# A change to a kernel

A Trainium2 kernel in raw Bass. Each change is traced through the code before it is run; then its result is given, and at the end why.

## The inputs

The reference program's inputs, by name, type and shape:

~~~text
x: float32 [6250, 256]
src: int32 [100000]
dst: int32 [100000]
edge_attr_128: float32 [100000, 128]
edge_attr_32: float32 [100000, 32]
edge_weight: float32 [100000]
L0_gnn_Wq: float32 [256, 256]
L0_gnn_bq: float32 [256]
L0_gnn_Wk: float32 [256, 256]
L0_gnn_bk: float32 [256]
L0_gnn_Wv: float32 [256, 256]
L0_gnn_bv: float32 [256]
L0_gnn_Wo: float32 [256, 256]
L0_gnn_bo: float32 [256]
L0_gnn_W1: float32 [256, 512]
L0_gnn_b1: float32 [512]
L0_gnn_W2: float32 [512, 256]
L0_gnn_b2: float32 [256]
L0_gnn_bn1_g: float32 [256]
L0_gnn_bn1_b: float32 [256]
L0_gnn_bn2_g: float32 [256]
L0_gnn_bn2_b: float32 [256]
L1_gnn_W_n2m: float32 [128, 256]
L1_gnn_b_n2m: float32 [128]
L1_gnn_W_r2m: float32 [128, 32]
L1_gnn_b_r2m: float32 [128]
L1_gnn_W_lin1: float32 [128, 128]
L1_gnn_W_lin2: float32 [128, 128]
L1_gnn_b_lin2: float32 [128]
L1_gnn_W_m2n: float32 [256, 128]
L2_gnn_Wn: float32 [256, 256]
L2_gnn_bn: float32 [256]
L2_gnn_We: float32 [256, 128]
L2_gnn_be: float32 [256]
L2_gnn_attn: float32 [1, 1, 256]
L3_gnn_W: float32 [256, 256]
L3_gnn_b: float32 [256]
~~~

## The kernel

This version passes the check below. Parts that the changes do not touch are left out, as marked.

~~~python
from contextlib import ExitStack
import numpy as np
import concourse.bass as bass
from concourse import mybir
F32 = mybir.dt.float32
BF16 = mybir.dt.bfloat16
I32 = mybir.dt.int32
ALU = mybir.AluOpType
ACT = mybir.ActivationFunctionType
AX_X = mybir.AxisListType.X
DVE_ENGINE = mybir.EngineType.DVE
PE_ENGINE = mybir.EngineType.PE
SP_ENGINE = mybir.EngineType.SP
P = 128
N_NODES, N_EDGES = 6250, 100000
D = 256
HEADS, HEAD_DIM = 8, 32
# ... lines 18 to 21 left out
N_PAD = NB * P
LAST = N_NODES - (NB - 1) * P
TILES = -(-N_EDGES // P)
GROUPS = -(-TILES // P)
E_PAD = GROUPS * P * P
G = 8
# ... lines 28 to 34 stand in the diff
BIG = 1e30
LN_EPS = BN_EPS = 1e-5
ATT0_SLOPE, ATT2_SLOPE = 0.2, 0.01
CUTOFF = 5.0
ROUNDER = 1.5 * 2.0 ** 23
ROW0 = D + HEADS
ACC_W = D + 2 * HEADS + 1
# ... lines 42 to 48 left out
for _name, _w in (("iota_k", STEPS), ("iota_n", P), ("ident", P), ("tile", GROUPS), ("p_first", 1), ("p_last", 1)):
# ... lines 50 to 72 left out
def build(nc, inp, out):
    top = ExitStack()
    with top:
        carriers = nc.alloc_semaphore("carriers")
        held = []
        def sem(name):
            held.append(nc.alloc_semaphore(name))
            return held[-1]
# ... lines 81 to 84 left out
        def sb(stack, name, shape, dt=F32):
            return stack.enter_context(nc.sbuf_tensor(name, shape, dt))
# ... lines 87 to 94 left out
        banks = top.enter_context(nc.psum_tensor("banks", [P, 8, 512], F32))
# ... lines 96 to 100 left out
        dst_loc = sb(top, "dst_loc", [P, STEPS])
        cutoff = sb(top, "cutoff", [P, STEPS])
        edge_q = sb(top, "edge_q", [P, STEPS])
# ... lines 104 to 106 left out
        same_last = sb(top, "same_last", [P, BATCHES + 1])
# ... lines 108 to 113 left out
        ones = sb(top, "ones", [P, P])
# ... lines 115 to 119 left out
        ident = const_("ident")
        iota_n = const_("iota_n")
        def node_rows(ap, b):
            return ap[bass.ds(b * P, P), :]
        st = ExitStack()
        with st:
# ... lines 126 to 147 left out
            const_in, dst_in, src_in, next_in, wgt_in, x_in = (sem(n) for n in (
                "const_in", "dst_in", "src_in", "next_in", "wgt_in", "x_in"))
            idx_dve = sem("idx_dve")
            sine_done = sem("sine_done")
            picked = sem("picked")
            key_turned = sem("key_turned")
            key_rows = sem("key_rows")
            key_out, key_back, restart_out, goes_on_in = (sem(n) for n in (
                "key_out", "key_back", "restart_out", "goes_on_in"))
            goes_on_ready, goes_on_spread = sem("goes_on_ready"), sem("goes_on_spread")
            restart_ready = sem("restart_ready")
# ... lines 159 to 305 left out
        def node_stage(tag, weights, weight_cols, load_extra, pe_mm, dve_row, act_mid, pool_extra, table, row_w, row_init, extra_alloc):
            st = ExitStack()
            with st:
# ... lines 309 to 315 left out
                steps, root_ready = sem(f"{tag}_coef_steps"), sem(f"{tag}_root")
                h_ready, turned, hT_ready, product, row_ready = (sem(f"{tag}_{n}") for n in (
                    "h_ready", "turned", "hT_ready", "product", "row_ready"))
                mid_product, mid_ready = (sem(f"{tag}_mid_product"), sem(f"{tag}_mid_ready")) if act_mid else (None, None)
                row_taken = sem(f"{tag}_row_taken") if pool_extra else None
                row_free = [sem(f"{tag}_stored{u}") for u in range(2)]
                chain = sem(f"{tag}_chain") if load_extra else None
                S = dict(w=w, h=h, hT=hT, row=row, extra=extra, product=product, row_ready=row_ready, chain=chain, mid_product=mid_product,
                         mid_ready=mid_ready, hT_ready=hT_ready, row_taken=row_taken)
                with nc.Block() as blk:
                    @blk.sync
                    def _(sp):
# ... lines 328 to 330 left out
                        def store(b, u, _):
                            sp.wait_ge(row_ready, ready(b))
                            sp.sem_inc(carriers, 1)
                            sp.dma_start(node_rows(table, b), row[:, u, :]).then_inc(row_free[u], 16)
# ... lines 335 to 345 left out
                    def _(act):
# ... lines 347 to 351 left out
                        nc.scalar.activation(work[:, 3, :], work[:, 2, :], ACT.Sqrt, bias=eps[:, 0:1]).then_inc(root_ready, 1)
                        act.wait_ge(steps, COEF_STEP)
                        def normed(b, u):
                            act.wait_ge(turned, free(b))
                            nc.scalar.activation(h[:, u, :], X[:, bass.ds(b, 1), :].squeeze(1), ACT.Relu,
                                                 bias=nbias[:, bass.ds(b, 1)], scale=rstd[:, bass.ds(b, 1)]).then_inc(h_ready, 1)
# ... lines 358 to 409 left out
        def qkv_row(dve, b, u, S):
            bias, qk = S["extra"]
            row, chain = S["row"], S["chain"]
            v = nc.vector
            v.tensor_tensor(qk[:, u, :], banks[:, 2 + 2 * u, 0:2 * D], bias[:, 0:2 * D], ALU.add).then_inc(chain, 1)
# ... lines 415 to 417 left out
            v.scalar_tensor_tensor(qk[:, u, 0:D], qk[:, u, 0:D], float(HEAD_DIM) ** -0.5, qk[:, u, D:2 * D], ALU.mult, ALU.mult).then_inc(chain, 1)
            dve.wait_ge(chain, 2 * b + 2)
            v.tensor_reduce(row[:, u, D:ROW0], qk[:, u, 0:D].rearrange("p (h c) -> p h c", h=HEADS), AX_X, ALU.add).then_inc(S["row_ready"], 1)
        def keep_scores(pool, b, u, S):
            pool.wait_ge(S["row_ready"], ready(b))
            nc.gpsimd.tensor_copy(scores[:, bass.ds(b, 1), :].squeeze(1), S["row"][:, u, D:ROW0]).then_inc(S["row_taken"], 1)
# ... lines 424 to 438 left out
        def filter_mid(act, b, u, S):
            act.wait_ge(S["mid_product"], ready(b))
            act.wait_ge(S["product"], free(b))
            nc.scalar.activation(S["extra"][:, u, :], banks[:, 2 + u, 0:P], ACT.Identity, bias=col("b_n2m")).then_inc(S["mid_ready"], 1)
# ... lines 443 to 453 left out
        def wn_row(dve, b, u, S):
            vectors, junk = S["extra"]
            row, chain = S["row"], S["chain"]
            nc.vector.tensor_tensor(row[:, u, 0:D], banks[:, 2 + u, 0:D], vectors[:, 0:D], ALU.add).then_inc(chain, 1)
            dve.wait_ge(chain, b + 1)
            nc.vector.scalar_tensor_tensor(junk[:, u, :], row[:, u, 0:D], 1.0, vectors[:, D:2 * D], ALU.mult, ALU.mult,
                                           accum_out=row[:, u, D + 1:D + 2]).then_inc(S["row_ready"], 1)
        gcn_mm = wn_mm
        def gcn_row(dve, b, u, S):
            dve.wait_ge(S["row_taken"], free(b))
            nc.vector.tensor_scalar(S["row"][:, u, :], banks[:, 2 + u, 0:D], dinv[:, bass.ds(b, 1)], None, ALU.mult).then_inc(S["row_ready"], 1)
# ... lines 465 to 471 stand in the diff
                pool.wait_ge(staged, n + 1)
                pool.sem_inc(carriers, 1)
# ... lines 474 to 485 stand in the diff
            return nc.values_load_multi_w_load_instructions(
                step_block[0:1, bass.ds(n * G, G)], engines=[engine], min_val=0, max_val=NB - 1,
                skip_runtime_bounds_check_because="clamped when they were made")[1]
        def summed(j, q):
            return (j + RING) * G + q + 1
        def sum_tile(pe, j, q, onehot, rows, summed_tile, added, width):
            pe.wait_ge(added, j * G + q + 1)
            nc.tensor.matmul(banks[:, 2 + q % 4, 0:width], onehot, rows, start=True, stop=True).then_inc(summed_tile, 1)
        def add_tile(dve, j, q, block, summed_tile, added, width):
            dve.wait_ge(summed_tile, summed(j, q))
            dve.wait_ge(added, j * G + q + 4)
            at = acc[:, bass.ds(block, 1), 0:width].squeeze(1)
            nc.vector.tensor_tensor(at, at, banks[:, 2 + q % 4, 0:width], ALU.add).then_inc(added, 1)
        def softmax_edges(tag, table, row_w, sum_w, heads):
            many = heads > 1
            slope = ATT0_SLOPE if many else ATT2_SLOPE
            GH = G * heads
            ring_w = max(row_w, sum_w)
            st = ExitStack()
            with st:
# ... lines 506 to 511 stand in the diff
                sums = sb(st, f"{tag}_sums", [P, 3, GH])
                leaky = sb(st, f"{tag}_leaky", [P, RING, 3, GH])
                power = sb(st, f"{tag}_power", [P, 2, GH])
                scale_to = sb(st, f"{tag}_scale_to", [P, heads])
                ends = sb(st, f"{tag}_ends", [P, RING, 2, heads])
# ... lines 517 to 544 stand in the diff
                            sp.wait_ge(scan_ready, free(n))
                            sp.sem_inc(carriers, 1)
                            sp.dma_start(restart[:, u, :], restart_line[bass.ds(n * SLOTS, SLOTS + 1)].partition_broadcast(heads)).then_inc(restart_in[u], 16)
                        load(0, 0)
                        with sp.Fori(0, BATCHES // 2) as i:
                            load(2 * i + 1, 1)
                            load(2 * i + 2, 0)
                        sp.wait_ge(restart_in[0], 16 * (BATCHES // 2 + 1))
# ... lines 553 to 558 stand in the diff
                                act.wait_ge(dst_scores, n)
                                nc.scalar.copy(hotT[:, 4 * g:4 * g + 4, :], banks[:, 6, :].rearrange("p (q e) -> p q e", q=4)).then_inc(hotT_ready, 1)
                        def exponent(n, u):
                            act.wait_ge(power_ready, n + 1)
                            if many:
                                to = rows[:, u, :, D:D + 2 * HEADS].rearrange("p t (c h) -> p c t h", c=2)
# ... lines 565 to 573 stand in the diff
                        exponent(0, 0)
                        with act.Fori(0, TURNS) as i:
                            for r in range(RING):
# ... lines 577 to 595 stand in the diff
                                    pe.wait_ge(hotT_ready, n * (G // 4) + q // 4 + 1)
                                last = nc.tensor.matmul(banks[:, 7, DST_AT + q * heads:DST_AT + (q + 1) * heads], hotT[:, q, :],
                                                        scores[:, bass.ds(blocks[q], 1), :].squeeze(1), start=True, stop=True)
                            last.then_inc(dst_scores, 1)
                        def turn_val(n):
                            pe.wait_ge(val_ready, n + 1)
                            for q in range(G):
                                last = nc.tensor.transpose(banks[0:heads, q // 4, (q % 4) * P:(q % 4 + 1) * P], val[:, q * heads:(q + 1) * heads], ident)
                            last.then_inc(val_turned, 1)
                        def turn_max(n):
                            pe.wait_ge(scan_ready, ready(n))
                            for q in range(G):
                                last = nc.tensor.matmul(banks[:, 7, MAX_AT + q * heads:MAX_AT + (q + 1) * heads],
# ... lines 609 to 650 stand in the diff
                        dve.sem_inc(scan_ready, 2)
                        dve.sem_inc(added, 4)
                        v.memset(maxes[:, :], 0.0).then_inc(scan_fwd, 1)
                        v.memset(leaky[:, :, :, :], 0.0)
# ... lines 655 to 675 stand in the diff
                                dve.wait_ge(dst_scores, n + 1)
                                dst = banks[:, 7, DST_AT:DST_AT + GH]
                                v.tensor_tensor(val[:, :].rearrange("p (t h) -> p t h", t=G), rows[:, u, :, D:ROW0],
                                                dst.rearrange("p (t h) -> p t h", t=G), ALU.max).then_inc(val_ready, 1)
                                v.tensor_copy(at_dst[:, :], dst).then_inc(logit_ready, 1)
                            else:
# ... lines 682 to 729 stand in the diff
                            if many:
                                num = acc[:, bass.ds(block, 1), 0:D].squeeze(1).rearrange("p (h c) -> p h c", h=HEADS)
                                den = acc[:, bass.ds(block, 1), D:D + 2 * HEADS].squeeze(1).rearrange("p (c h) -> p c h", c=2)
                                v.tensor_tensor(num, num, scale_to[:, :].unsqueeze(2).broadcast_to([P, HEADS, HEAD_DIM]), ALU.mult)
                                v.tensor_tensor(den, den, scale_to[:, :].unsqueeze(1).broadcast_to([P, 2, HEADS]), ALU.mult).then_inc(scaled, 1)
                            else:
# ... lines 736 to 768 stand in the diff
                rows = sb(st, f"{tag}_rows", [P, RING, G, width])
                stage = sb(st, f"{tag}_stage", [P, RING, G], I32)
                hot = sb(st, f"{tag}_hot", [P, RING, G, P])
                if filtered:
                    loc = sb(st, f"{tag}_loc", [P, RING, 2, G])
                    radial = sb(st, f"{tag}_radial", [P, RING, G, RADIAL])
# ... lines 775 to 783 left out
                gathered = [sem(f"{tag}_gathered{u}") for u in range(RING)]
                staged, hot_ready, summed_tile, added = (sem(f"{tag}_{n}") for n in ("staged", "hot_ready", "summed_tile", "added"))
                if filtered:
                    radial_ready = [sem(f"{tag}_radial_in{u}") for u in range(RING)]
                    edge_ready = [sem(f"{tag}_edge_in{u}") for u in range(RING)]
                    (loc_ready, radial_psum, radialT_ready, filters, filtered_rows, logits, products, w_in, attn_ready,
                     we_attn_psum, we_attn_ready) = (sem(f"{tag}_{n}") for n in (
                         "loc_ready", "radial_psum", "radialT_ready", "filters", "filtered_rows", "logits", "products", "w_in",
                         "attn_ready", "we_attn_psum", "we_attn_ready"))
# ... lines 793 to 799 stand in the diff
                            for to, name in ((wr, "w_r2m"), (br, "b_r2m"), (we, "we")):
                                sp.dma_start(to[:, :], inp[name]).then_inc(w_in, 16)
                            def load(n, u):
                                tiles = nc.values_load_multi_w_load_instructions(
                                    step_tile[0:1, bass.ds(n * G, G)], engines=[SP_ENGINE], min_val=0, max_val=TILES - 1,
                                    skip_runtime_bounds_check_because="clamped when they were made")[1]
# ... lines 806 to 813 left out
                            with sp.Fori(0, TURNS) as i:
                                for r in range(RING):
                                    load(i * RING + r + 1, (r + 1) % RING)
                            for u in range(RING):
                                sp.wait_ge(radial_ready[u], 16 * G * (TURNS + (u == 0)))
                                sp.wait_ge(edge_ready[u], 16 * G * (TURNS + (u == 0)))
                        @blk.scalar
                        def _(act):
# ... lines 822 to 827 left out
                            with act.Fori(0, TURNS) as i:
# ... lines 829 to 831 left out
                    def _(pe):
                        pe.sem_inc(summed_tile, RING * G)
# ... lines 834 to 842 left out
                        def turn_radial(n, u):
                            pe.wait_ge(radial_ready[u], arrived(n, u))
                            for g in range(2):
                                pe.wait_ge(radialT_ready, 2 * n + g)
                                nc.tensor.transpose(banks[:, 6 + g, 0:P], radial[:, u, 4 * g:4 * g + 4, :].rearrange("p q c -> p (q c)"), ident).then_inc(radial_psum, 1)
                        def make_filters(n):
                            for g in range(2):
                                pe.wait_ge(filtered_rows, 2 * n + g)
                                pe.wait_ge(radialT_ready, 2 * n + g + 1)
                                nc.tensor.matmul(banks[:, g, :], ones[0:1, :], br[:, :], start=True, stop=False)
                                nc.tensor.matmul(banks[:, g, :], radialT[:, g, :], wr[:, :], start=False, stop=True).then_inc(filters, 1)
                        def sums_of(j, u, q):
                            if q == 0:
                                if filtered:
                                    pe.wait_ge(filtered_rows, 2 * j + 2)
                                else:
                                    pe.wait_ge(gathered[u], arrived(j, u))
                                pe.wait_ge(hot_ready, j + 1)
                            sum_tile(pe, j, q, hot[:, u, q, :], rows[:, u, q, :], summed_tile, added, width)
# ... lines 862 to 864 left out
                        with pe.Fori(0, TURNS) as i:
                            for r in range(RING):
                                j, u, un = i * RING + r, r, (r + 1) % RING
                                for q in range(G // 2):
                                    sums_of(j, u, q)
                                if filtered:
                                    turn_radial(j + 1, un)
                                    make_filters(j + 1)
                                for q in range(G // 2, G):
                                    sums_of(j, u, q)
                    @blk.vector
                    def _(dve):
                        v = nc.vector
                        dve.sem_inc(added, 4)
                        if filtered:
                            dve.sem_inc(logits, RING)
                            for k in range(2):
                                last = v.tensor_scalar(attn[:, k, :], ones[:, :], col("attn", k), None, ALU.mult)
                            last.then_inc(attn_ready, 1)
                            dve.wait_ge(we_attn_psum, 1)
                            v.tensor_copy(we_attn[:, :], banks[:, 2, 0:EDGE_DIM])
                            v.tensor_copy(be_attn[:, :], banks[:, 2, EDGE_DIM:EDGE_DIM + 1]).then_inc(we_attn_ready, 1)
                            dve.wait_ge(we_attn_ready, 1)
                        def one_hot(n, u):
                            where = dst_loc[:, bass.ds(n * G, G)]
                            if not filtered:
                                v.tensor_tensor(hot[:, u, :, :], iota_n.unsqueeze(1).broadcast_to([P, G, P]),
                                                where.unsqueeze(2).broadcast_to([P, G, P]), ALU.is_equal).then_inc(hot_ready, 1)
                                return
                            v.tensor_copy(loc[:, u, 0, :], where)
                            v.tensor_copy(loc[:, u, 1, :], cutoff[:, bass.ds(n * G, G)]).then_inc(loc_ready, 1)
                            dve.wait_ge(loc_ready, n + 1)
                            for q in range(G):
                                last = v.tensor_scalar(hot[:, u, q, :], iota_n, loc[:, u, 0, q:q + 1], loc[:, u, 1, q:q + 1], ALU.is_equal, ALU.mult)
                            last.then_inc(hot_ready, 1)
                        def filter_batch(n, u):
                            dve.wait_ge(gathered[u], arrived(n, u))
                            for g in range(2):
                                dve.wait_ge(filters, 2 * n + g + 1)
                                to = rows[:, u, 4 * g:4 * g + 4, :]
                                v.tensor_tensor(to, to, banks[:, g, :].rearrange("p (q f) -> p q f", q=4), ALU.mult).then_inc(filtered_rows, 1)
                        def edge_logits(n, u):
                            dve.wait_ge(edge_ready[u], arrived(n, u))
                            v.tensor_tensor(logit_part[:, :, :], edge_in[:, u, :, :], we_attn[:, :].unsqueeze(1).broadcast_to([P, G, EDGE_DIM]), ALU.mult).then_inc(products, 1)
                            dve.wait_ge(products, n + 1)
                            v.tensor_reduce(edge_q[:, bass.ds(n * G, G)], logit_part[:, :, :], AX_X, ALU.add).then_inc(logits, 1)
                        one_hot(0, 0)
# ... lines 912 to 914 left out
                        with dve.Fori(0, TURNS) as i:
                            for r in range(RING):
                                j, u, un = i * RING + r, r, (r + 1) % RING
                                blocks = load_blocks(DVE_ENGINE, j)
                                one_hot(j + 1, un)
                                for q in range(G // 2):
                                    add_tile(dve, j, q, blocks[q], summed_tile, added, width)
                                if filtered:
                                    filter_batch(j + 1, un)
                                    edge_logits(j + 1, un)
                                for q in range(G // 2, G):
                                    add_tile(dve, j, q, blocks[q], summed_tile, added, width)
                        if filtered:
                            dve.wait_ge(logits, BATCHES + 1 + RING)
# ... lines 929 to 950 left out
        def column_root(act, whole, scaling, steps, root_ready):
            act.wait_ge(steps, BN_VAR_STEP)
            nc.scalar.activation(scaling[:, 0, :], whole[:, :, 1], ACT.Sqrt, bias=eps[:, 0:1]).then_inc(root_ready, 1)
# ... lines 954 to 963 left out
        def attention_out(RT, part, whole, scaling):
            st = ExitStack()
            with st:
# ... lines 967 to 975 left out
                w_in, steps, root = sem("ao_w_in"), sem("ao_steps"), sem("ao_root")
                values_in = [sem(f"ao_values_in{u}") for u in range(2)]
                own_part, with_sum, att_ready, turned, attT_ready, h_ready, product, kept = (sem(f"ao_{n}") for n in (
                    "own_part", "with_sum", "att_ready", "turned", "attT_ready", "h_ready", "product", "kept"))
                bn_steps, bn_root = sem("ao_bn_steps"), sem("ao_bn_root")
                DEG_STEP, LAST_STEP = 2, 6
                with nc.Block() as blk:
# ... lines 983 to 991 left out
                    def _(act):
# ... lines 993 to 996 left out
                        nc.scalar.activation(per_node[:, 2, :], degree[:, :], ACT.Sqrt, bias=ones[:, 0:1]).then_inc(root, 1)
                        def normed(b, u):
                            act.wait_ge(product, free(b))
                            nc.scalar.activation(h[:, u, :], X[:, bass.ds(b, 1), :].squeeze(1), ACT.Relu,
                                                 bias=nbias[:, bass.ds(b, 1)], scale=rstd[:, bass.ds(b, 1)]).then_inc(h_ready, 1)
# ... lines 1002 to 1012 left out
                    def _(pe):
# ... lines 1014 to 1022 left out
                        def block(b, u, more):
# ... lines 1024 to 1028 left out
                            for f in range(2):
                                to = banks[:, 2 + u, f * P:(f + 1) * P]
# ... lines 1031 to 1142 left out
        def add_layer0(RT, scaling):
            st = ExitStack()
            with st:
                normed = sb(st, "al_normed", [P, 2, 2, P])
                normed_ready, turned, updated = sem("al_normed_ready"), sem("al_turned"), sem("al_updated")
                with nc.Block() as blk:
                    @blk.scalar
                    def _(act):
                        act.sem_inc(normed_ready, 2)
                        def block(b, u, _):
                            act.wait_ge(turned, free(b))
                            for f in range(2):
                                last = nc.scalar.activation(normed[:, u, f, :], RT[:, f, bass.ds(b * P, P)], ACT.Identity,
                                                            bias=scaling[:, 1, f:f + 1], scale=scaling[:, 0, f:f + 1])
# ... lines 1157 to 1260 left out
        def gcn_out():
            st = ExitStack()
            with st:
                bias = sb(st, "gc_bias", [P, D])
# ... lines 1265 to 1321 left out
    def padded(array, rows, value=0):
# ... lines 1323 to 1364 left out
~~~

## The check

Each version is built for the chip and then run in the instruction-level simulator with its race detector on. The run must end, and the outputs must be finite and agree with the reference within bounds. A version can fail by a data race, a semaphore race, a deadlock, NaN or inf, wrong values, a read of memory that it has not written, or a refusal by the build. The simulator fills memory that was never written with NaN and refuses most reads of bytes that still belong to an earlier tile.

## Change 1, to the kernel above

~~~diff
--- before.py
+++ after.py
@@ -28,7 +28,7 @@
 RING = 4
 BATCHES = -(-(TILES + NB - 1) // G)
 TURNS = BATCHES // RING
-STEPS = (BATCHES + 2) * G
+STEPS = (BATCHES + 3) * G
 HALF = STEPS // 2
 SLOTS = G * P
 NO_NODE = 1 << 24
@@ -465,7 +465,7 @@
         def keep_own(pool, b, u, S):
             pool.wait_ge(S["row_ready"], ready(b))
             nc.gpsimd.tensor_copy(acc[:, bass.ds(b, 1), 0:D].squeeze(1), S["row"][:, u, :]).then_inc(S["row_taken"], 1)
-        def gather_batches(pool, table, width, rows, stage, staged, gathered, summed_tile):
+        def gather_batches(pool, table, width, rows, stage, staged, gathered, summed_tile, ahead):
             def gather(n, u):
                 pool.wait_ge(summed_tile, summed(n - RING, G - 1))
                 nc.gpsimd.tensor_copy(stage[:, u, :], src_idx[:, bass.ds(n * G, G)]).then_inc(staged, 1)
@@ -474,12 +474,13 @@
                 for q in range(G):
                     nc.gpsimd.indirect_dma_start(out=rows[:, u, q, 0:width], out_offset=None, in_=table,
                                                  in_offset=bass.IndirectOffsetOnAxis(ap=stage[:, u, q:q + 1], axis=0)).then_inc(gathered[u], 16)
-            gather(0, 0)
+            for n in range(ahead):
+                gather(n, n)
             with pool.Fori(0, TURNS) as i:
                 for r in range(RING):
-                    gather(i * RING + r + 1, (r + 1) % RING)
+                    gather(i * RING + r + ahead, (r + ahead) % RING)
             for u in range(RING):
-                pool.wait_ge(gathered[u], 16 * G * (TURNS + (u == 0)))
+                pool.wait_ge(gathered[u], 16 * G * (TURNS + (u < ahead)))
         def arrived(n, u):
             return (n - u) * (16 * G // RING) + 16 * G
         def load_blocks(engine, n):
@@ -506,6 +507,7 @@
                 rows = sb(st, f"{tag}_rows", [P, RING, G, ring_w])
                 stage = sb(st, f"{tag}_stage", [P, RING, G], I32)
                 hot = sb(st, f"{tag}_hot", [P, RING, G, P])
+                apart = sb(st, f"{tag}_apart", [P, G, P])
                 restart = sb(st, f"{tag}_restart", [heads, 2, SLOTS + 1], BF16)
                 maxes = sb(st, f"{tag}_maxes", [heads, SLOTS])
                 val = sb(st, f"{tag}_val", [P, GH])
@@ -517,28 +519,24 @@
                 if many:
                     hotT = sb(st, f"{tag}_hotT", [P, G, P])
                     at_dst = sb(st, f"{tag}_at_dst", [P, GH])
-                    plain = None
                 else:
                     weight = sb(st, f"{tag}_weight", [P, RING, G])
-                    plain = sb(st, f"{tag}_plain", [P, RING, 2, P])
-                    loc = sb(st, f"{tag}_loc", [P, RING, G])
+                    weighted_hot = sb(st, f"{tag}_weighted_hot", [P, 2, G, P])
                 gathered = [sem(f"{tag}_gathered{u}") for u in range(RING)]
                 restart_in = [sem(f"{tag}_restart_in{u}") for u in range(2)]
-                (staged, hot_ready, val_ready, val_turned, scan_fwd, scan_ready, max_turned, leaky_ready, power_ready, exp_ready,
+                (staged, apart_ready, hot_ready, val_ready, val_turned, scan_fwd, scan_ready, max_turned, leaky_ready, power_ready, ends_ready, exp_ready,
                  weighted, delta_ready, scale_ready, scaled, summed_tile, added, logit_ready) = (sem(f"{tag}_{n}") for n in (
-                     "staged", "hot_ready", "val_ready", "val_turned", "scan_fwd", "scan_ready", "max_turned", "leaky_ready",
-                     "power_ready", "exp_ready", "weighted", "delta_ready", "scale_ready", "scaled", "summed_tile", "added", "logit_ready"))
+                     "staged", "apart_ready", "hot_ready", "val_ready", "val_turned", "scan_fwd", "scan_ready", "max_turned", "leaky_ready",
+                     "power_ready", "ends_ready", "exp_ready", "weighted", "delta_ready", "scale_ready", "scaled", "summed_tile", "added", "logit_ready"))
                 if many:
                     hotT_psum, hotT_ready, dst_scores, sums_ready = (sem(f"{tag}_{n}") for n in (
                         "hotT_psum", "hotT_ready", "dst_scores", "sums_ready"))
-                else:
-                    loc_ready = sem(f"{tag}_loc_ready")
                 scan_psum = banks[0:heads, 0:2, :].rearrange("h b e -> h (b e)")
                 DST_AT, MAX_AT = 0, 128
                 with nc.Block() as blk:
                     @blk.gpsimd
                     def _(pool):
-                        gather_batches(pool, table, row_w, rows, stage, staged, gathered, summed_tile)
+                        gather_batches(pool, table, row_w, rows, stage, staged, gathered, summed_tile, 2)
                     @blk.sync
                     def _(sp):
                         def load(n, u):
@@ -553,6 +551,14 @@
                         sp.wait_ge(restart_in[1], 16 * (BATCHES // 2))
                     @blk.scalar
                     def _(act):
+                        def one_hot(n, u):
+                            if not isinstance(n, int) or n > 0:
+                                act.wait_ge(hot_ready, n)
+                            for q in range(G):
+                                last = nc.scalar.activation(apart[:, q, :], iota_n, ACT.Abs, bias=dst_loc[:, bass.ds(n * G + q, 1)], scale=-1.0)
+                            last.then_inc(apart_ready, 1)
+                            act.wait_ge(apart_ready, n + 1)
+                            nc.scalar.activation(hot[:, u, :, :], apart[:, :, :], ACT.Relu, bias=ones[:, 0:1], scale=-1.0).then_inc(hot_ready, 1)
                         def keep_hotT(n):
                             for g in range(G // 4):
                                 act.wait_ge(hotT_psum, n * (G // 4) + g + 1)
@@ -565,9 +571,16 @@
                                 nc.scalar.activation(to, power[:, :, :].rearrange("p c (t h) -> p c t h", t=G), ACT.Exp).then_inc(exp_ready, 1)
                             else:
                                 nc.scalar.activation(weight[:, u, :], power[:, 0, :], ACT.Exp).then_inc(exp_ready, 1)
+                                act.wait_ge(exp_ready, n + 1)
+                                act.wait_ge(summed_tile, summed(n - 2, G - 1))
+                                for q in range(G):
+                                    nc.scalar.activation(weighted_hot[:, u % 2, q, :], hot[:, u, q, :], ACT.Copy, scale=weight[:, u, q:q + 1]).then_inc(weighted, 1)
                             act.wait_ge(delta_ready, n + 1)
                             act.wait_ge(scaled, n)
                             nc.scalar.activation(scale_to[:, :], banks[:, 6, 0:heads], ACT.Exp).then_inc(scale_ready, 1)
+                        for n in range(3):
+                            one_hot(n, n)
+                        act.wait_ge(hot_ready, 3)
                         if many:
                             keep_hotT(0)
                             keep_hotT(1)
@@ -577,19 +590,20 @@
                                 if many:
                                     keep_hotT(i * RING + r + 2)
                                 exponent(i * RING + r + 1, (r + 1) % RING)
+                                one_hot(i * RING + r + 3, (r + 3) % RING)
                     @blk.tensor
                     def _(pe):
                         pe.sem_inc(summed_tile, RING * G)
-                        def dst_side(n, u):
+                        def turn_hot(n, u, g):
+                            if g == 0:
+                                pe.wait_ge(hot_ready, n + 1)
+                                pe.wait_ge(scale_ready, max(n - 1, 0) if isinstance(n, int) else n - 1)
+                            pe.wait_ge(hotT_ready, n * (G // 4) + g)
+                            for q in range(4 * g, 4 * g + 4):
+                                last = nc.tensor.transpose(banks[:, 6, (q % 4) * P:(q % 4 + 1) * P], hot[:, u, q, :], ident)
+                            last.then_inc(hotT_psum, 1)
+                        def dst_side(n):
                             blocks = load_blocks(PE_ENGINE, n)
-                            pe.wait_ge(hot_ready, n + 1)
-                            for g in range(G // 4):
-                                pe.wait_ge(hotT_ready, n * (G // 4) + g)
-                                if g == 0:
-                                    pe.wait_ge(scale_ready, dst_after(n))
-                                for q in range(4 * g, 4 * g + 4):
-                                    last = nc.tensor.transpose(banks[:, 6, (q % 4) * P:(q % 4 + 1) * P], hot[:, u, q, :], ident)
-                                last.then_inc(hotT_psum, 1)
                             pe.wait_ge(logit_ready, n)
                             for q in range(G):
                                 if q % 4 == 0:
@@ -609,42 +623,47 @@
                                                         maxes[:, q * P:(q + 1) * P], ident[0:heads, 0:heads], start=True, stop=True)
                             last.then_inc(max_turned, 1)
                         def delta(n, u):
-                            pe.wait_ge(power_ready, n + 1)
+                            pe.wait_ge(ends_ready, n + 1)
                             pe.wait_ge(scale_ready, n)
-                            if many:
-                                before, first = hot[:, (u - 1) % RING, G - 1, :], hot[:, u, 0, :]
-                            else:
-                                before, first = plain[:, (u - 1) % RING, 1, :], plain[:, u, 0, :]
+                            before, first = hot[:, (u - 1) % RING, G - 1, :], hot[:, u, 0, :]
                             nc.tensor.matmul(banks[:, 6, 0:heads], before, ends[:, u, 1, :], start=True, stop=False)
                             nc.tensor.matmul(banks[:, 6, 0:heads], first, ends[:, u, 0, :], start=False, stop=True).then_inc(delta_ready, 1)
                         def sums_of(j, u, q):
-                            if q == 0:
-                                pe.wait_ge(weighted, j + 1)
-                            sum_tile(pe, j, q, hot[:, u, q, :], rows[:, u, q, 0:sum_w], summed_tile, added, sum_w)
+                            if many:
+                                if q == 0:
+                                    pe.wait_ge(weighted, j + 1)
+                                by = hot[:, u, q, :]
+                            else:
+                                pe.wait_ge(weighted, j * G + q + 1)
+                                by = weighted_hot[:, u % 2, q, :]
+                            sum_tile(pe, j, q, by, rows[:, u, q, 0:sum_w], summed_tile, added, sum_w)
                         if many:
-                            dst_after = lambda n: 0
-                            dst_side(0, 0)
-                            turn_val(0)
-                            dst_side(1, 1)
-                            dst_after = lambda n: n - 1
+                            for n in range(2):
+                                for g in range(G // 4):
+                                    turn_hot(n, n, g)
+                                dst_side(n)
+                                if n == 0:
+                                    turn_val(0)
                         else:
                             turn_val(0)
                         turn_max(0)
                         delta(0, 0)
+                        turn_val(1)
                         with pe.Fori(0, TURNS) as i:
                             for r in range(RING):
-                                j, u, un = i * RING + r, r, (r + 1) % RING
-                                turn_val(j + 1)
-                                for q in range(3):
-                                    sums_of(j, u, q)
+                                j, u, un, u2 = i * RING + r, r, (r + 1) % RING, (r + 2) % RING
+                                for g in range(G // 4):
+                                    if many:
+                                        turn_hot(j + 2, u2, g)
+                                    for q in (2 * g, 2 * g + 1):
+                                        sums_of(j, u, q)
                                 if many:
-                                    dst_side(j + 2, (r + 2) % RING)
-                                for q in range(3, 5):
-                                    sums_of(j, u, q)
+                                    dst_side(j + 2)
                                 turn_max(j + 1)
-                                for q in range(5, G):
+                                for q in range(4, G):
                                     sums_of(j, u, q)
                                 delta(j + 1, un)
+                                turn_val(j + 2)
                     @blk.vector
                     def _(dve):
                         v = nc.vector
@@ -655,21 +674,8 @@
                         v.memset(hot[:, RING - 1, :, :], 0.0)
                         if many:
                             v.memset(rows[:, :, :, ACC_W - 1:ACC_W], 1.0)
-                        else:
-                            v.memset(plain[:, RING - 1, :, :], 0.0)
                         v.memset(ends[:, :, :, :], 0.0).then_inc(leaky_ready, 1)
                         dve.wait_ge(leaky_ready, 1)
-                        def one_hot(n, u):
-                            where = dst_loc[:, bass.ds(n * G, G)]
-                            if many:
-                                v.tensor_tensor(hot[:, u, :, :], iota_n.unsqueeze(1).broadcast_to([P, G, P]),
-                                                where.unsqueeze(2).broadcast_to([P, G, P]), ALU.is_equal).then_inc(hot_ready, 1)
-                            else:
-                                v.tensor_copy(loc[:, u, :], where).then_inc(loc_ready, 1)
-                                dve.wait_ge(loc_ready, n + 1)
-                                for end, q in ((0, 0), (1, G - 1)):
-                                    last = v.tensor_scalar(plain[:, u, end, :], iota_n, loc[:, u, q:q + 1], None, ALU.is_equal)
-                                last.then_inc(hot_ready, 1)
                         def value(n, u):
                             dve.wait_ge(gathered[u], arrived(n, u))
                             if many:
@@ -682,48 +688,45 @@
                                 v.tensor_tensor(sums[:, 0, :].unsqueeze(2), rows[:, u, :, D + 1:D + 2], edge_q[:, bass.ds(n * G, G)].unsqueeze(2), ALU.add).then_inc(logit_ready, 1)
                                 dve.wait_ge(logit_ready, n + 1)
                                 v.scalar_tensor_tensor(val[:, :], sums[:, 0, :], slope, sums[:, 0, :], ALU.mult, ALU.max).then_inc(val_ready, 1)
-                        def scans(n, w):
+                        def scan_on(n, w):
                             dve.wait_ge(val_turned, n + 1)
                             dve.wait_ge(restart_in[w], (n - w) * 8 + 16)
                             dve.wait_ge(max_turned, n)
                             dve.wait_ge(scan_ready, n + 2)
                             v.tensor_tensor_scan(maxes[:, :], restart[:, w, 0:SLOTS], scan_psum, maxes[:, SLOTS - 1:SLOTS],
                                                  ALU.add, ALU.max).then_inc(scan_fwd, 1)
+                        def scan_back(n, w):
                             dve.wait_ge(scan_fwd, n + 2)
                             back = maxes[:, :][:, ::-1]
                             v.tensor_tensor_scan(back, restart[:, w, 1:SLOTS + 1][:, ::-1], back, -BIG, ALU.add, ALU.max).then_inc(scan_ready, 1)
-                        def powers(n, u):
+                        top_of = banks[:, 7, MAX_AT:MAX_AT + GH]
+                        def take_max(n, u):
                             dve.wait_ge(max_turned, n + 1)
-                            top_of = banks[:, 7, MAX_AT:MAX_AT + GH]
                             if many:
                                 dve.wait_ge(logit_ready, n + 1)
                                 v.tensor_tensor(sums[:, 0, :].rearrange("p (t h) -> p t h", t=G), rows[:, u, :, D:ROW0],
                                                 at_dst[:, :].rearrange("p (t h) -> p t h", t=G), ALU.add)
                                 v.tensor_tensor(sums[:, 1, :], at_dst[:, :], at_dst[:, :], ALU.add)
                                 v.tensor_tensor(sums[:, 2, :], top_of, at_dst[:, :], ALU.add).then_inc(sums_ready, 1)
-                                dve.wait_ge(sums_ready, n + 1)
-                                v.scalar_tensor_tensor(leaky[:, u, :, :], sums[:, :, :], slope, sums[:, :, :], ALU.mult, ALU.max).then_inc(leaky_ready, 1)
-                                dve.wait_ge(leaky_ready, n + 2)
                             else:
+                                dve.wait_ge(exp_ready, n)
+                                v.tensor_tensor(power[:, 0, :], val[:, :], top_of, ALU.subtract).then_inc(power_ready, 1)
                                 v.tensor_copy(leaky[:, u, 2, :], top_of).then_inc(leaky_ready, 1)
-                                v.tensor_tensor(power[:, 0, :], val[:, :], top_of, ALU.subtract)
-                                dve.wait_ge(leaky_ready, n + 2)
+                        def leak(n, u):
+                            dve.wait_ge(sums_ready, n + 1)
+                            v.scalar_tensor_tensor(leaky[:, u, :, :], sums[:, :, :], slope, sums[:, :, :], ALU.mult, ALU.max).then_inc(leaky_ready, 1)
+                        def powers(n, u):
+                            dve.wait_ge(leaky_ready, n + 2)
                             highest = leaky[:, u, 2, :]
+                            if many:
+                                v.tensor_tensor(power[:, :, :], leaky[:, u, 0:2, :], highest.unsqueeze(1).broadcast_to([P, 2, GH]), ALU.subtract).then_inc(power_ready, 1)
                             v.tensor_scalar(ends[:, u, 0, :], highest[:, 0:heads], same_first[:, bass.ds(n, 1)], -1.0, ALU.mult, ALU.mult)
-                            last = v.tensor_scalar(ends[:, u, 1, :], leaky[:, (u - 1) % RING, 2, GH - heads:GH], same_last[:, bass.ds(n, 1)], None, ALU.mult)
-                            if many:
-                                last = v.tensor_tensor(power[:, :, :], leaky[:, u, 0:2, :], highest.unsqueeze(1).broadcast_to([P, 2, GH]), ALU.subtract)
-                            last.then_inc(power_ready, 1)
+                            v.tensor_scalar(ends[:, u, 1, :], leaky[:, (u - 1) % RING, 2, GH - heads:GH], same_last[:, bass.ds(n, 1)], None, ALU.mult).then_inc(ends_ready, 1)
                         def weigh(n, u):
                             dve.wait_ge(exp_ready, n + 1)
-                            if many:
-                                to = rows[:, u, :, 0:D].rearrange("p t (h c) -> p t h c", h=HEADS)
-                                e = rows[:, u, :, D:ROW0].unsqueeze(3).broadcast_to([P, G, HEADS, HEAD_DIM])
-                                v.tensor_tensor(to, to, e, ALU.mult).then_inc(weighted, 1)
-                            else:
-                                for q in range(G):
-                                    last = v.tensor_scalar(hot[:, u, q, :], iota_n, loc[:, u, q:q + 1], weight[:, u, q:q + 1], ALU.is_equal, ALU.mult)
-                                last.then_inc(weighted, 1)
+                            to = rows[:, u, :, 0:D].rearrange("p t (h c) -> p t h c", h=HEADS)
+                            e = rows[:, u, :, D:ROW0].unsqueeze(3).broadcast_to([P, G, HEADS, HEAD_DIM])
+                            v.tensor_tensor(to, to, e, ALU.mult).then_inc(weighted, 1)
                         def rescale(j, block):
                             dve.wait_ge(scale_ready, j + 1)
                             dve.wait_ge(added, j * G + 4)
@@ -736,33 +739,41 @@
                                 at = acc[:, bass.ds(block, 1), 0:sum_w].squeeze(1)
                                 v.tensor_scalar(at, at, scale_to[:, 0:1], None, ALU.mult).then_inc(scaled, 1)
                             dve.wait_ge(scaled, j + 1)
-                        one_hot(0, 0)
-                        if many:
-                            one_hot(1, 1)
                         value(0, 0)
                         dve.wait_ge(scan_fwd, 1)
-                        scans(0, 0)
+                        scan_on(0, 0)
+                        scan_back(0, 0)
+                        take_max(0, 0)
+                        if many:
+                            leak(0, 0)
                         powers(0, 0)
-                        weigh(0, 0)
+                        value(1, 1)
+                        if many:
+                            weigh(0, 0)
                         with dve.Fori(0, TURNS) as i:
                             for r in range(RING):
-                                j, u, un = i * RING + r, r, (r + 1) % RING
+                                j, u, un, w = i * RING + r, r, (r + 1) % RING, (r + 1) % 2
                                 blocks = load_blocks(DVE_ENGINE, j)
-                                value(j + 1, un)
+                                def add(q):
+                                    add_tile(dve, j, q, blocks[q], summed_tile, added, sum_w)
+                                rescale(j, blocks[0])
+                                scan_on(j + 1, w)
+                                add(0)
+                                scan_back(j + 1, w)
+                                add(1)
+                                add(2)
+                                take_max(j + 1, un)
+                                add(3)
                                 if many:
-                                    one_hot(j + 2, (r + 2) % RING)
-                                else:
-                                    one_hot(j + 1, un)
-                                rescale(j, blocks[0])
-                                for q in range(3):
-                                    add_tile(dve, j, q, blocks[q], summed_tile, added, sum_w)
-                                scans(j + 1, (r + 1) % 2)
-                                for q in range(3, 6):
-                                    add_tile(dve, j, q, blocks[q], summed_tile, added, sum_w)
+                                    leak(j + 1, un)
+                                add(4)
                                 powers(j + 1, un)
-                                for q in range(6, G):
-                                    add_tile(dve, j, q, blocks[q], summed_tile, added, sum_w)
-                                weigh(j + 1, un)
+                                add(5)
+                                add(6)
+                                value(j + 2, (r + 2) % RING)
+                                add(7)
+                                if many:
+                                    weigh(j + 1, un)
         def plain_edges(tag, table, width, filtered):
             st = ExitStack()
             with st:
@@ -793,7 +804,7 @@
                 with nc.Block() as blk:
                     @blk.gpsimd
                     def _(pool):
-                        gather_batches(pool, table, width, rows, stage, staged, gathered, summed_tile)
+                        gather_batches(pool, table, width, rows, stage, staged, gathered, summed_tile, 1)
                     if filtered:
                         @blk.sync
                         def _(sp):
~~~

### Trace

1. The hunks, in order.
- `STEPS` gains one batch, so `HALF` changes with it.
- `gather_batches` takes `ahead`: 2 in `softmax_edges`, 1 in `plain_edges`. It touches `rows`, `stage`, `gathered`.
- New SBUF tensor `apart`. `plain`, `loc`, `loc_ready` are removed. `weighted_hot`, `apart_ready`, `ends_ready` are added.
- ACT gains `one_hot`, filling `hot` through `apart`. With one head it also scales `hot` into `weighted_hot`.
- PE splits `dst_side` into `turn_hot` (bank 6) and `dst_side` (bank 7). `delta` reads `hot` and waits on `ends_ready`. `turn_val` moves one batch ahead (banks 0, 1).
- DVE loses `one_hot`, splits `scans` and `powers`, and runs `value(j + 2)`.

2. Sizes. `NB` = 49 and `TILES` = 782, so `BATCHES` = ceil(830/8) = 104, `TURNS` = 26, `STEPS` = 107·8 = 856. The last `one_hot` has n = 103+3 = 106 and reads `dst_loc` columns 848..855, inside. The last gather is n = 105, columns 840..847, inside. `powers` reaches n = 104, and `same_last` has 105 columns. The setup that uses `HALF` (now 428) is left out.

3. Gather counts. With `ahead` = 2, slots 0 and 1 receive 27 batches (0,4..104 and 1,5..105), slots 2 and 3 receive 26. The final wait of 128·(26 + (u < 2)) matches. `arrived(105, 1)` = 104·32+128 = 3456 = 27·128. `gather(n)` waits `summed(n - 4, 7)`, so the slot's previous sums have ended. Slot reuse holds.

4. Does PE overwrite banks 0 and 1 under a scan? `turn_val(j+2)` waits `val_ready >= j+3`. That comes from `value(j+2)`, issued on DVE after `scan_back(j+1)`, which waited `scan_fwd` for the scan reading those banks. Ordered. `val` itself is rewritten after `scan_on(j+1)` has waited `val_turned >= j+2`.

5. Bank 7, several heads. `dst_side(j+2)` waits `logit_ready >= j+2`, from `value(j+1)`, which follows `take_max(j)` on DVE with `sums_ready` waited between them. `turn_max(j+1)` waits for `scan_back(j+1)`, later still. `value(j+2)` reads bank 7 after `take_max(j+1)` waited `max_turned >= j+2`. No overlap remains.

6. Bank 6, several heads. `turn_hot(j+2, g=0)` waits `scale_ready >= j+1`, so ACT's read for batch j is over. `delta(j+1)` comes after `dst_side(j+2)`, whose `hotT_ready` waits cover both ACT copies out of bank 6. Closed by those waits.

7. Is there a cycle in the first trip, several heads? PE: `turn_hot(2)` needs `hot_ready` 3 and `scale_ready` 1, both from the ACT prologue. Sums 0..3 of batch 0 need `added` 1..4, and 4 is preset. `turn_max(1)` needs `scan_back(1)`, which DVE reaches after `add(0)`. Sums 4..7 need adds 0..3; `add(3)` stands after `take_max(1)`, which needs `turn_max(1)`. Before `add(7)`, `value(2)` needs `dst_scores` 3, already issued on PE. `weigh(1)` needs `exp_ready` 2, from `exponent(1)`, after `powers(1)`. A middle trip, j = 50, has the same order with 400 more on `added`. No cycle.

8. Reuse of `hot`. `one_hot(j+3)` overwrites the slot of batch j-1. ACT has just waited `delta_ready >= j+2` in `exponent(j+1)`; `delta(j+1)` follows every sum of batch j on PE, and the Trainium skill's TensorE page says matmuls start and complete in program order. `apart` is protected by `act.wait_ge(hot_ready, n)` and its read by `apart_ready`. The formula relu(1 − |dst − iota|) gives 1 on equality and 0 for other integers.

9. `weighted_hot`, one head. `exponent(n)` waits `summed(n - 2, 7)`: n = 2 gives 40, meaning batch 0 fully summed, and slot 0 is free. PE waits `weighted >= j*8+q+1`, matching eight increments per batch. Operands are SBUF tensors and a [P,1] scale, legal for ScalarE. `power` in the one-head case is guarded by `exp_ready >= n`.

10. The removed `plain` blocks. Formerly one-head `delta(0, 0)` read `plain`, written on DVE and published by `power_ready`, also DVE. Now it reads `hot[:, 3, 7, :]` and `hot[:, 0, 0, :]`. The first is the DVE memset, ahead of `ends_ready`. The second is written by ACT in `one_hot(0, 0)`, published by `hot_ready`. Which wait puts PE behind that?

11. PE's one-head prologue through `delta(0, 0)`: `turn_val(0)` waits `val_ready >= 1`; `turn_max(0)` waits `scan_ready`; `delta(0, 0)` waits `ends_ready >= 1` and `scale_ready >= 0`. The last is met at zero. `hot_ready` is waited on PE only in `turn_hot`, which runs only if `many`.

12. Could the order arrive through DVE? Before `ends_ready` reaches 1, DVE runs its memsets, `value(0, 0)` (`gathered[0]`, `logit_ready`), `scan_on(0)` (`val_turned`, `restart_in[0]`, `max_turned >= 0`, `scan_ready`), `scan_back`, `take_max(0)` (`max_turned >= 1`, `exp_ready >= 0`) and `powers(0)` (`leaky_ready >= 2`). None of these is raised by ACT except `exp_ready`, wanted at 0. Pool's batch-0 gather needs the preset `summed_tile` and its own `staged`; SP's restart load needs `scan_ready`. No ACT increment lies on the path. The ACT write of `hot[:, 0, 0, :]` and the PE read in `delta(0, 0)` are unordered. ACT is likely to finish sooner in time, but nothing enforces it.

13. Is it confined to the first batch? `delta(1, 1)` waits `scale_ready >= 1`, raised in `exponent(0)` after all three prologue `one_hot` calls, so it is ordered. With several heads, `turn_hot(0, 0, 0)` waits `hot_ready >= 1` before `delta`. Only one-head `delta(0, 0)` is open.

14. A second place: `value(105)` with one head reads `edge_q` columns 840..847, while `edge_logits` reaches n = 104 and writes up to 839. Whether the left-out setup fills those columns is not printed. The read occurs in the last trip, j = 103, and its scan is never run.

15. Forecast: bank rotation, gather counts and progress look sound. The missing wait before one-head `delta(0, 0)` exists on every schedule and is met in that phase's prologue, well before the possible unwritten `edge_q` read. The race detector should report ACT's write of `hot` against PE's read.

Verdict before the run: it fails with a data race (chance of passing: 7 in 100).

### Result

The version failed with a data race.

~~~text
RaceCondition: Single-core race (core 0)
READ(e2_hot) without proper synchronization with prior op WRITE(e2_hot) which is Activation instruction #2479, but this READ is only synchronized with Activation instructions through #2470.
Prior Instruction I-6632 : ACT Activation wait:S[e2_apart_ready]>=1 out=[dt.float32@e2_hot_set:[[4096, 128], [1, 1024]]] in=[dt.float32@e2_apart_set:[[1024, 128], [1, 1024]], dt.float32@ones_set:[[128, 128], [1, 1]], -1, 0] func=ActivationFunctionType.Relu  update:S[e2_hot_ready]++1
Current Instruction I-7022 :  PE Matmult out=[dt.float32@banks_set+3072:[[4096, 128], [1, 1]]] in=[dt.float32@e2_ends_set:[[8, 128], [1, 1]], dt.float32@e2_hot_set:[[4096, 128], [1, 128]]] start_tensor_calc=False stop_tensor_calc=True tile_size=(128, 128) tile_position=(0, 0)  update:S[e2_delta_ready]++1
~~~

## Trying a fix

Steps 10 to 12 found it: I-6632 is the Relu in `one_hot(0, 0)`, I-7022 the second matmul of `delta(0, 0)`, in `e2`. PE lacks a one-head `hot_ready` wait; only its prologue needs one. Step 14's likely unwritten `edge_q` columns are mended too, from 840 up.

~~~diff
--- before.py
+++ after.py
@@ -647,4 +647,5 @@
                         else:
                             turn_val(0)
+                            pe.wait_ge(hot_ready, 1)
                         turn_max(0)
                         delta(0, 0)
@@ -890,4 +891,5 @@
                         if filtered:
                             dve.sem_inc(logits, RING)
+                            v.memset(edge_q[:, (BATCHES + 1) * G:STEPS], 0.0)
                             for k in range(2):
                                 last = v.tensor_scalar(attn[:, k, :], ones[:, :], col("attn", k), None, ALU.mult)
~~~

The first `one_hot` raises `hot_ready` to 1 without needing PE, so the wait orders the read and adds no cycle; the later increments are ordered after that one. The memset covers `edge_q` columns 840 to 855, disjoint from those of `edge_logits`, and `attn_ready` is raised behind it on DVE. The remaining risk is a later fault in `e2` or in a phase after it that the race hid. Chance of passing: 84 in 100.

The patched version passed the check.

The run confirms that `pe.wait_ge(hot_ready, 1)` ends the reported race and that the rest of the check passes; the patched version was not run on a chip. It cures the fault and gives up nothing of the change: the wait stands once, outside the loop. `delta` could hold it instead, for every batch. The `edge_q` memset was never run without the wait, nor the wait without it, so its need is not proven.

## Why change 1 failed

The rule, from the Trainium skill's overview, is that engines run independently and order only through semaphores. Before the change the operand was `plain`, written on DVE ahead of `power_ready`, a DVE increment that `delta` waited on. The producer moved to another engine and its ordering did not follow. A chip could therefore read stale bytes; no version was run on one.

The trace in hindsight. The forecast was right. Steps 10 to 12 decided it, and they hold. Recounted: `STEPS` 856, `arrived(105, 1)` 3456, `summed(0, 7)` 40, the `edge_q` columns 840..847. Step 14's doubt rests on left-out setup, and neither run settles it: the failing run reported only the race, and the patched version fills the columns from 840 up. Step 12's guess that ACT finishes sooner is not run on a chip. Steps 4 to 9 get support from the patched version, which passed.

To carry over. When a change moves the writer of an operand to another engine or makes a reader use a different buffer, list the waits on the reading engine for each mode and for the first, peeled call, and check that one of them is reached only after the new writer has finished, either by the new writer's own increment or through a chain of waits on other engines.
